# A change to a kernel

A Trainium2 kernel in raw Bass. Each change is traced through the code before it is run; then its result is given, and at the end why.

## The inputs

The reference program's inputs, by name, type and shape:

~~~text
x: float32 [16, 256, 512]
ctx_2048: float32 [16, 256, 512]
g_xattn: float32 [1]
g_ffn: float32 [1]
L0_xattn_ssm_kernel: float32 [32, 512]
L0_xattn_D: float32 [32]
L0_ffn_gate_up_packed: int32 [2816, 64]
L0_ffn_gate_up_scales: float16 [4, 2816]
L0_ffn_down_packed: int32 [512, 176]
L0_ffn_down_scales: float16 [11, 512]
~~~

## The kernel

This version passes the check below. Parts that the changes do not touch are left out, as marked.

~~~python
from contextlib import ExitStack
import concourse.bass as bass
from concourse import mybir
F32 = mybir.dt.float32
F16 = mybir.dt.float16
I32 = mybir.dt.int32
ALU = mybir.AluOpType
ACT = mybir.ActivationFunctionType
AX_X = mybir.AxisListType.X
AX_XY = mybir.AxisListType.XY
RMAX = bass.bass_isa.ReduceOp.max
P = 128
BATCH, CHANNELS, L = 16, 256, 512
HD = 8
HEADS = CHANNELS // HD
LB = L // P
QUAD = 4
ROWS = QUAD * P
INNER = 1408
IC = INNER // P
GU = 2 * IC
HALF = HD * 8
EXT = HALF + 32
PAIRS = 4 * HALF + 32
SLOTS_Z = 5
LN_EPS = 1e-5
RMS_EPS = 1e-6
TB = 2
DB = IC // 2 + 1
SIZES = [2, 2] + [QUAD] * ((HEADS - QUAD) // QUAD)
GROUPS = len(SIZES)
FIRST_HEAD = [sum(SIZES[:g]) for g in range(GROUPS + 1)]
GROUP_OF = [g for g in range(GROUPS) for _ in range(SIZES[g])]
X1_SLOTS = 9
BANKS = 3
TILE_TICKS = 4
STEP_TICKS = 3
TILES = GROUPS * GU
GROUP_TICKS = GU * TILE_TICKS
STEPS = {TILE_TICKS * at + 1 + STEP_TICKS * k: (at // GU, at % GU, k) for at in range(TILES) for k in range(LB)}
SCALED = {}
for _tick in sorted(STEPS):
    if STEPS[_tick][2] < LB - 1:
        SCALED[STEPS[_tick]] = len(SCALED) + 1
TICKS = {}
def place(tick, stage, *what):
    TICKS.setdefault(int(tick), []).append((stage,) + what)
for _at in range(GROUPS * IC):
    _tick = TILE_TICKS * (2 * _at + 1) + 1 + STEP_TICKS * (LB - 1)
    place(_tick, "make_h", _at // IC, _at % IC)
    place(_tick + 1, "h_high", _at // IC, _at % IC)
    place(_tick + 2, "h_low", _at // IC, _at % IC)
HEAD_TICKS = GROUP_TICKS // QUAD
WINDOWS = [None, None, 0, 34] + [GROUP_TICKS * (2 + n // QUAD) - 10 - (QUAD - n % QUAD) * HEAD_TICKS
                                 for n in range(HEADS - QUAD)]
WINDOWS.append(WINDOWS[-1] + HEAD_TICKS)
WINDOW = [(0, "add_attention", -1), (0, "load_taps", 1), (0, "conv", 0, 0, 0), (1, "weigh", 0, 0), (3, "sum", 0, 0), (2, "scale_c", 1),
          (3, "norm_scalars", -1), (4, "normalise", -1), (4, "conv", 0, 1, 0), (5, "conv", 0, 1, 1), (6, "weigh", 0, 1), (7, "sum", 0, 1),
          (6, "turn_c", 1), (1, "load_c", 2), (7, "take_c", 1), (7, "turn_x", -1), (8, "pairs", 1, 0), (8, "x_high", -1),
          (8, "conv", 0, 2, 0), (9, "conv", 0, 2, 1), (9, "x_low", -1), (10, "conv", 0, 2, 2), (10, "pairs", 1, 1),
          (11, "weigh", 0, 2), (12, "sum", 0, 2), (11, "high", 1, 0), (11, "make_q", 1), (12, "low", 1, 0), (13, "high", 1, 1),
          (2, "load_x", 2), (14, "conv", 0, 3, 0), (15, "turn_q", 1), (15, "conv", 0, 3, 1), (16, "take_q", 1),
          (15, "stats", 2), (15, "low", 1, 1), (16, "conv", 0, 3, 2), (17, "conv", 0, 3, 3), (18, "weigh", 0, 3), (19, "sum", 0, 3),
          (18, "scalars", 2), (21, "turn_out", 0)]
for _n in range(2, HEADS + 1):
    _wide = WINDOWS[_n + 1] - WINDOWS[_n] if _n < HEADS else HEAD_TICKS
    for _at, _stage, _shift, *_rest in WINDOW:
        _own = _n + _shift
        if _own < HEADS and (_shift >= 0 or _n > 2):
            place(WINDOWS[_n] + _at * _wide // HEAD_TICKS, _stage, _own, *_rest)
DOWN_CHUNKS = [0, 1, 2, 3, 5, 6, 7, 7, 10, 11, 11]
SQUARE_AT, MEAN_AT, FINISH_AT = 12, 13, 16
def place_down(tick, head, chunks, square, mean, finish):
    for c in range(IC):
        place(tick + chunks[c], "down", head, c)
    place(tick + square, "square_y", head)
    place(tick + mean, "y_scalars", head)
    place(tick + finish, "finish", head)
for _n in range(HEADS - QUAD):
    _g = GROUP_OF[_n]
    _i = _n - FIRST_HEAD[_g] + (0 if _g > 1 else 2 - _g)
    place_down(GROUP_TICKS * (_g + 1) + 8 + HEAD_TICKS * _i, _n, DOWN_CHUNKS, SQUARE_AT, MEAN_AT, FINISH_AT)
for _i in range(QUAD):
    place_down(GROUP_TICKS * GROUPS + 8 + IC * _i, HEADS - QUAD + _i, range(IC), IC, IC + 1, IC + 2)
LAST_TICK = max(TICKS) + 1
GATE_BATCHES = [(0, 2), (2, 2), (4, 2), (6, 2), (8, 2), (10, 1)]
DOWN_BATCHES = [(0, 2), (2, 2), (4, 2)]
MAX_COLS = 2 * 2 * P
GATE_AT = {4: 3, 13: 4, 22: 5}
DOWN_AT = {60: 0, 84: 1, 110: 2}
for _tick, _batch in GATE_AT.items():
    place(_tick, "unpack_gate", _batch)
for _tick, _batch in DOWN_AT.items():
    place(_tick, "unpack_down", _batch)
place(28, "split_scales")
place(32, "store_scales")
place(40, "spread_scales")
DOWN_STEPS = 2 * len(DOWN_BATCHES) + 4
def gate_words(batch):
    first, count = GATE_BATCHES[batch]
    return LB * first * 2 * P // 4, LB * count * 2 * P // 4
def columns(g):
    first = FIRST_HEAD[g] % QUAD
    return slice(first * P, (first + SIZES[g]) * P)
def wait(eng, sem, count):
    if not isinstance(count, int) or count > 0:
        eng.wait_ge(sem, count)
def flamingo_block(nc, x, ctx, g_xattn, g_ffn, taps, skip, gu_packed, gu_scales, dn_packed, dn_scales,
                   identity, out):
    with ExitStack() as es:
        def sb(name, shape, dt):
            return es.enter_context(nc.sbuf_tensor(name, shape, dt))
        def ps(name, shape, dt=F32):
            return es.enter_context(nc.psum_tensor(name, shape, dt))
        def sem(name):
            return es.enter_context(nc.semaphore(name))
        toeplitz = nc.dram_tensor("toeplitz_taps", [HEADS, 2, P + L], F16, kind="Internal").ap()
        tap_scale = nc.dram_tensor("tap_scale", [HEADS + QUAD, 1], F32, kind="Internal").ap()
        dn_rows = nc.dram_tensor("dn_rows", [2, IC, L], F16, kind="Internal").ap()
        w_gu = sb("w_gu", [P, LB, 2 * INNER], F16)
        w_dn = sb("w_dn", [P, 2, IC, L], F16)
        ident = sb("ident", [P, P], F32)
        x_in = sb("x_in", [P, 4, L], F32)
        c_in = sb("c_in", [P, 2, L], F32)
# ... lines 125 to 132 left out
        o_cols = sb("o_cols", [P, 2, LB, P], F32)
# ... lines 134 to 156 left out
        GW = LB * 2 * INNER // 4
        DW = DB * L // 4
        VW = LB * MAX_COLS // 4
        DN = TB * L // 4
# ... lines 161 to 174 left out
        def h_at(g, part, c, rows):
            if g < 2:
                return (first_h, second_h)[g][:, part, c, rows]
            if g % 2 == 0:
                return h_even[:, part, c, rows]
            return (odd_high, odd_low)[part][:, c, rows]
# ... lines 181 to 183 left out
        def col(n):
            return const[:, n:n + 1]
        sums = ps("gate_up", [P, BANKS, ROWS])
        y_sum = ps("y_sum", [P, L])
        conv_banks = [ps("conv", [P, 2, 512]), sums[:, 0:2]]
        def conv_home(head, n):
            return conv_banks[n % 2 if head < 2 else 0]
        def tile_bank(g, tile):
            return sums[:, (g * GU + tile) % BANKS, columns(g)]
        def y_home(head):
            spared = head - (HEADS - QUAD)
            return sums[:, spared - 1, :] if spared > 0 else y_sum[:, :]
        turn_a = ps("turn_a", [P, 512])
        turn_b = ps("turn_b", [P, 512])
        small_in, k_loaded, dn_loaded, scales_in = sem("small_in"), sem("k_loaded"), sem("dn_loaded"), sem("scales_in")
        gu_loaded = [sem(f"gu_loaded{n}") for n in range(2)]
        peaks_turned, peaks_wide = sem("peaks_turned"), sem("peaks_wide")
        x_loaded = [sem(f"x_loaded{n}") for n in range(4)]
        c_loaded = [sem(f"c_loaded{n}") for n in range(2)]
        t_loaded = [sem(f"t_loaded{n}") for n in range(2)]
        factor_loaded = sem("factor_loaded")
        taps_stored, factors_stored, ident_in = sem("taps_stored"), sem("factors_stored"), sem("ident_in")
        stored = [sem(f"stored{n}") for n in range(X1_SLOTS)]
        z_zeroed = sem("z_zeroed")
        zeroed, k_step, w_small, tanh_done = sem("zeroed"), sem("k_step"), sem("w_small"), sem("tanh_done")
        bits_done, w_scaled, scales_split, rows_stored = (
            sem("bits_done"), sem("w_scaled"), sem("scales_split"), sem("rows_stored"))
        step_ready, step_done, step_scaled = sem("step_ready"), sem("step_done"), sem("step_scaled")
        dn_spread = sem("dn_spread")
        c_peak, x_moments, c_clamped, x_aggr, c_pow, var_ready, c_recip = (
            sem("c_peak"), sem("x_moments"), sem("c_clamped"), sem("x_aggr"), sem("c_pow"), sem("var_ready"),
            sem("c_recip"))
        rs_ready, q_scale, q_affine, row_factor = sem("rs_ready"), sem("q_scale"), sem("q_affine"), sem("row_factor")
        c_rows_ready, q_rows_ready, c_turned, q_turned = (
            sem("c_rows_ready"), sem("q_rows_ready"), sem("c_turned"), sem("q_turned"))
        c_cols_ready, q_cols_ready, pairs_ready, pairs_hi, pairs_lo = (
            sem("c_cols_ready"), sem("q_cols_ready"), sem("pairs_ready"), sem("pairs_hi"), sem("pairs_lo"))
        conv_done, z_filled, o_ready = sem("conv_done"), sem("z_filled"), sem("o_ready")
        out_turned, x1_ready, x1_moments, x1_aggr, var2_ready, rs2_ready, xn_affine = (
            sem("out_turned"), sem("x1_ready"), sem("x1_moments"), sem("x1_aggr"), sem("var2_ready"),
            sem("rs2_ready"), sem("xn_affine"))
        xn_rows_ready, xn_turned, xn_hi, xn_lo = (
            sem("xn_rows_ready"), sem("xn_turned"), sem("xn_hi"), sem("xn_lo"))
        gate_done, up_done, silu_done, h_ready, h_hi, h_lo = (
            sem("gate_done"), sem("up_done"), sem("silu_done"), sem("h_ready"), sem("h_hi"), sem("h_lo"))
        y_done, squared, mean_square, y_rs, y_scale, out_ready = (
            sem("y_done"), sem("squared"), sem("mean_square"), sem("y_rs"), sem("y_scale"), sem("out_ready"))
        def small(head, c, n=1):
            return head_small[:, head % 4, c:c + n]
        def spread(ap, step, count):
            a = [list(pair) for pair in ap.ap]
            return bass.AP(tensor=ap.tensor, offset=ap.offset, ap=[a[0], a[1], [step, count], a[2]])
        block = es.enter_context(nc.Block())
        def rows_of(tensor, head, half):
            return tensor[8 * half:8 * half + 8, head * HD:head * HD + HD, :].rearrange("b i l -> i b l")
        def load_x(eng, head):
            wait(eng, x1_ready, head - 3)
            for half in range(2):
                eng.dma_start(x_in[64 * half:64 * half + 64, head % 4, :],
                              rows_of(x, head, half)).then_inc(x_loaded[head % 4], 16)
        @block.sync
        def _(sp):
            def load_c(head):
                wait(sp, c_turned, head - 1)
                for half in range(2):
                    sp.dma_start(c_in[64 * half:64 * half + 64, head % 2, :],
                                 rows_of(ctx, head, half)).then_inc(c_loaded[head % 2], 16)
            def load_taps(head):
                wait(sp, conv_done, (head - 1) * LB)
                first = toeplitz[head:head + 1, 0, 1:1 + L]
                windows = bass.AP(tensor=first.tensor, offset=first.offset, ap=[[1, P], [P + L, 2], [1, L]])
                sp.dma_start(t_in[:, head % 2, :, :], windows).then_inc(t_loaded[head % 2], 16)
            def load_factors():
                first = tap_scale[0:HEADS, 0:1]
                everywhere = bass.AP(tensor=first.tensor, offset=first.offset, ap=[[0, P], [1, HEADS]])
                sp.dma_start(tap_factor[:, :], everywhere).then_inc(factor_loaded, 16)
            def store(head):
                sp.wait_ge(out_ready, head + 1)
                for half in range(2):
                    sp.dma_start(rows_of(out, head, half),
                                 x1[64 * half:64 * half + 64, head % X1_SLOTS, :]).then_inc(stored[head % X1_SLOTS], 16)
            def store_scales():
                sp.wait_ge(scales_split, 5)
                sp.dma_start(dn_rows.rearrange("a g o -> a (g o)").rearrange("a (p c) -> p a c", p=P),
                             scale16[:, :, :]).then_inc(rows_stored, 16)
            def spread_scales():
                sp.wait_ge(rows_stored, 16)
                for part in range(2):
# ... lines 272 to 316 left out
            for n in range(X1_SLOTS):
                sp.wait_ge(stored[n], 32 * len(range(n, HEADS, X1_SLOTS)))
        @block.tensor
        def _(pe):
            turned = {"c": 0, "q": 0, "out": 0, "x": 0}
            def turn(bank, src, done):
                for b in range(LB):
                    mm = pe.transpose(bank[:, P * b:P * b + P], src[:, b], ident[:, :])
                mm.then_inc(done, 1)
            def turn_c(head):
                wait(pe, c_cols_ready, turned["c"] * 2)
                wait(pe, x1_ready, turned["out"])
                pe.wait_ge(c_rows_ready, head + 1)
                turn(turn_a, c_in[:, head % 2, :].rearrange("p (b t) -> p b t", b=LB), c_turned)
                turned["c"] += 1
            def turn_q(head):
                wait(pe, q_cols_ready, turned["q"] * 2)
                wait(pe, xn_lo, turned["x"])
                pe.wait_ge(q_rows_ready, head + 1)
                turn(turn_b, q_rows[:, :].rearrange("p (b t) -> p b t", b=LB), q_turned)
                turned["q"] += 1
            def turn_out(head):
                wait(pe, c_cols_ready, turned["c"] * 2)
                wait(pe, x1_ready, turned["out"])
                pe.wait_ge(o_ready, (head + 1) * LB)
                turn(turn_a, o_cols[:, head % 2], out_turned)
                turned["out"] += 1
            def turn_x(head):
                wait(pe, q_cols_ready, turned["q"] * 2)
                wait(pe, xn_lo, turned["x"])
                pe.wait_ge(xn_rows_ready, head + 1)
                turn(turn_b, xn_rows[:, :].rearrange("p (b t) -> p b t", b=LB), xn_turned)
                turned["x"] += 1
            def conv(head, n, b):
                if b == 0:
                    wait(pe, z_filled, (head * LB + n - (head < 2)) * 3)
                    if n == 0:
                        pe.wait_ge(t_loaded[head % 2], (head // 2 + 1) * 16)
                    if n % 2 == 0:
                        pe.wait_ge(pairs_lo, head * 2 + n // 2 + 1)
                for part, moving in ((0, (pair_hi, pair_lo)), (1, (pair_hi,))):
                    w = t_in[:, head % 2, part, (n - b) * P:(n - b + 1) * P]
                    for m in moving:
                        for half in range(2):
                            mm = pe.matmul(conv_home(head, n)[:, half, 0:PAIRS], w, m[:, head % 2, 2 * b + half, :],
                                           start=(b == 0 and part == 0 and m is pair_hi),
                                           stop=(b == n and part == 1))
                if b == n:
                    mm.then_inc(conv_done, 1)
            def gate_up_step(g, tile, k):
                at = g * GU + tile
                if k > 0:
                    pe.wait_ge(step_scaled, SCALED[g, tile, k - 1])
                else:
                    if tile == 0:
                        pe.wait_ge(xn_lo, FIRST_HEAD[g + 1])
                    if g == 0 and tile % 2 == 0:
                        pe.wait_ge(w_scaled, 1 + [first <= tile // 2 < first + count
                                                  for first, count in GATE_BATCHES].index(True))
                    if at >= BANKS:
                        pe.wait_ge(h_ready if (at - BANKS) % 2 else silu_done, (at - BANKS) // 2 + 1)
                bank = tile_bank(g, tile)
                w = w_gu[:, k, tile * P:(tile + 1) * P]
                pe.matmul(bank, w, xn_cols[:, g % 2, 0, k, columns(g)], start=(k == 0), stop=False,
                          skip_group_check=(k > 0))
                mm = pe.matmul(bank, w, xn_cols[:, g % 2, 1, k, columns(g)], start=False, stop=True,
                               skip_group_check=(k > 0))
                if k < LB - 1:
                    mm.then_inc(step_done, 1)
                elif tile % 2:
                    mm.then_inc(up_done, 1)
                else:
                    mm.then_inc(gate_done, 1)
            def down(head, c):
                g = GROUP_OF[head]
                s = head - FIRST_HEAD[g]
                if c == 0:
                    if head == 0:
                        pe.wait_ge(w_scaled, len(GATE_BATCHES) + DOWN_STEPS)
                    if head <= HEADS - QUAD:
                        wait(pe, out_ready, head)
                    elif head == HEADS - QUAD + 1:
                        pe.wait_ge(silu_done, GROUPS * IC)
                        pe.wait_ge(h_ready, GROUPS * IC)
                if s == 0:
                    pe.wait_ge(h_lo, g * IC + c + 1)
                bank = y_home(head)
                rows = slice(s * P, s * P + P)
                pe.matmul(bank, h_at(g, 0, c, rows), w_dn[:, 0, c, :], start=(c == 0), stop=False)
                pe.matmul(bank, h_at(g, 0, c, rows), w_dn[:, 1, c, :], start=False, stop=False)
                mm = pe.matmul(bank, h_at(g, 1, c, rows), w_dn[:, 0, c, :], start=False, stop=(c == IC - 1))
                if c == IC - 1:
                    mm.then_inc(y_done, 1)
            pe.wait_ge(ident_in, 16)
            turn_c(0)
            turn_q(0)
            turn_c(1)
            for n in range(3):
                for b in range(n + 1):
                    conv(0, n, b)
            turn_q(1)
            for b in range(LB):
                conv(0, 3, b)
            pe.wait_ge(q_cols_ready, 4)
            pe.wait_ge(w_small, 2)
            pe.transpose(turn_b[0:32, 0:P], peaks_at[:, :], ident[:, :]).then_inc(peaks_turned, 1)
            turn_out(0)
            conv(1, 0, 0)
            pe.wait_ge(peaks_wide, 2)
            pe.transpose(turn_b[:, P:P + 32], peaks_row[:, 0:P], ident[0:32, 0:32]).then_inc(peaks_turned, 1)
            conv(1, 1, 0)
            conv(1, 1, 1)
            pe.wait_ge(w_small, 3)
            turn_x(0)
            for b in range(3):
                conv(1, 2, b)
            turn_c(2)
            for b in range(LB):
                conv(1, 3, b)
            turn_q(2)
            turn_out(1)
            turn_x(1)
            for tick in range(LAST_TICK):
                step = STEPS.get(tick)
                if step:
                    gate_up_step(*step)
                for stage, *what in TICKS.get(tick, []):
                    if stage == "conv":
                        conv(*what)
                    elif stage == "turn_c":
                        turn_c(*what)
                    elif stage == "turn_q":
                        turn_q(*what)
                    elif stage == "turn_out":
                        turn_out(*what)
                    elif stage == "turn_x":
                        turn_x(*what)
                    elif stage == "down":
                        down(*what)
        @block.scalar
        def _(act):
            def scale_c(head):
                act.wait_ge(c_recip, head + 1)
                act.activation(c_in[:, head % 2, :], c_in[:, head % 2, :], ACT.Copy,
                               scale=small(head, CREC)).then_inc(c_rows_ready, 1)
            def make_q(head):
                wait(act, q_turned, head)
                act.wait_ge(q_affine, head + 1)
                act.activation(q_rows[:, :], x_in[:, head % 4, :], ACT.Identity, scale=small(head, QS),
                               bias=small(head, QB)).then_inc(q_rows_ready, 1)
            def extend(dst, bank, done, scale):
                src = bank[:, :].rearrange("p (g c) -> p g c", c=HALF)
                act.activation(dst[:, :, 0:HALF], src, ACT.Copy, scale=scale).then_inc(done, 1)
                act.activation(dst[:, :, HALF:EXT], src[:, :, 0:EXT - HALF], ACT.Copy, scale=scale).then_inc(done, 1)
            def take_c(head):
                wait(act, pairs_ready, head * 4)
                act.wait_ge(c_turned, head + 1)
                extend(c_cols, turn_a, c_cols_ready, 32.0)
            def take_q(head):
                wait(act, z_filled, (head - 1) * LB * 3)
                act.wait_ge(q_turned, head + 1)
                extend(q_cols[:, head % 2], turn_b, q_cols_ready, 1.0)
            def pairs_high(head, n):
                if n == 0:
                    wait(act, conv_done, (head - 1) * LB)
                act.wait_ge(pairs_ready, head * 4 + 2 * n + 2)
                act.activation(pair_hi[:, head % 2, 4 * n:4 * n + 4, :], pair32[:, 4 * n:4 * n + 4, :],
                               ACT.Copy).then_inc(pairs_hi, 1)
            def normalise(head):
                wait(act, xn_turned, head)
                act.wait_ge(xn_affine, head + 1)
                act.activation(xn_rows[:, :].rearrange("p (t k m) -> p t k m", t=LB, k=2),
                               x1[:, head % X1_SLOTS, :].rearrange("p (t m k) -> p t k m", t=LB, k=2),
                               ACT.Identity, scale=small(head, RS2),
                               bias=small(head, QB2)).then_inc(xn_rows_ready, 1)
            def x_high(head):
                act.wait_ge(xn_turned, head + 1)
                at = head % QUAD * P
                act.activation(xn_cols[:, GROUP_OF[head] % 2, 0, :, at:at + P],
                               turn_b[:, :].rearrange("p (b r) -> p b r", b=LB), ACT.Copy).then_inc(xn_hi, 1)
            def silu(g, u):
                pair = g * IC + u
                if pair >= 2:
                    act.wait_ge(h_lo, pair - 1)
                act.wait_ge(gate_done, pair + 1)
                act.activation(silu_g[:, pair % 2, columns(g)], tile_bank(g, 2 * u), ACT.Silu,
                               scale=step_scale[:, LB - 1, u:u + 1]).then_inc(silu_done, 1)
            def rescale(g, tile, k):
                u, up = tile // 2, tile % 2
                if g == 0 and tile == 0 and k == 0:
                    act.wait_ge(step_ready, 6)
                act.wait_ge(step_done, SCALED[g, tile, k])
                bank = tile_bank(g, tile)
                act.activation(bank, bank, ACT.Copy,
                               scale=step_scale[:, k, up * IC + u:up * IC + u + 1]).then_inc(step_scaled, 1)
            def h_high(g, u):
                pair = g * IC + u
                if u == 0 and g >= 2:
                    act.wait_ge(y_done, FIRST_HEAD[g - 1])
                act.wait_ge(h_ready, pair + 1)
                act.activation(h_at(g, 0, u, slice(0, SIZES[g] * P)), silu_g[:, pair % 2, columns(g)],
                               ACT.Copy).then_inc(h_hi, 1)
            def square_y(head):
                wait(act, squared, head * 2)
                wait(act, mean_square, head - 1)
                act.wait_ge(y_done, head + 1)
                act.activation(square[:, :], y_home(head), ACT.Square,
                               scale=L ** -0.5, accum_out=tile_small[:, head % 2, 0:1]).then_inc(squared, 2)
            load_x(act, 0)
            act.dma_start(ident[:, :], identity).then_inc(ident_in, 16)
            act.dma_start(gate_scales[:, :, :], gu_scales).then_inc(scales_in, 16)
            act.dma_start(scales[:, :], dn_scales).then_inc(scales_in, 16)
            head_words = gate_words(0)[1]
            act.dma_start(packed_gu[:, 0:head_words], gu_packed[:, 0:head_words]).then_inc(gu_loaded[0], 16)
            scale_c(0)
            take_c(0)
            make_q(0)
            take_q(0)
            scale_c(1)
            pairs_high(0, 0)
            pairs_high(0, 1)
            take_c(1)
            act.dma_start(packed_gu[:, head_words:GW], gu_packed[:, head_words:GW]).then_inc(gu_loaded[1], 16)
            act.dma_start(packed_dn, dn_packed).then_inc(dn_loaded, 16)
            act.wait_ge(small_in, 32)
            act.activation(col(TANH_X), col(TANH_X), ACT.Tanh).then_inc(tanh_done, 1)
            act.activation(col(TANH_F), col(TANH_F), ACT.Tanh).then_inc(tanh_done, 1)
            make_q(1)
            take_q(1)
            pairs_high(1, 0)
            pairs_high(1, 1)
            normalise(0)
            x_high(0)
            scale_c(2)
            make_q(2)
            take_c(2)
            take_q(2)
            pairs_high(2, 0)
            pairs_high(2, 1)
            normalise(1)
            x_high(1)
            for tick in range(LAST_TICK):
                step = STEPS.get(tick)
                if step:
                    g, tile, k = step
                    if k < LB - 1:
                        rescale(g, tile, k)
                    elif tile % 2 == 0:
                        silu(g, tile // 2)
                for stage, *what in TICKS.get(tick, []):
                    if stage == "scale_c":
                        scale_c(*what)
                    elif stage == "make_q":
                        make_q(*what)
                    elif stage == "take_c":
                        take_c(*what)
                    elif stage == "take_q":
                        take_q(*what)
                    elif stage == "high":
                        pairs_high(*what)
                    elif stage == "normalise":
                        normalise(*what)
                    elif stage == "x_high":
                        x_high(*what)
                    elif stage == "square_y":
                        square_y(*what)
# ... lines 583 to 585 left out
        def _(pool):
            def pairs(head, n):
                if n == 0:
                    wait(pool, pairs_hi, head * 2)
                    wait(pool, pairs_lo, head * 2)
                    pool.wait_ge(c_cols_ready, head * 2 + 2)
                g = slice(4 * n, 4 * n + 4)
                first = c_cols[:, g, 0:HALF]
                pool.tensor_tensor(pair32[:, g, 0:4 * HALF].rearrange("p g (d c) -> p g d c", d=4),
                                   spread(first, 0, 4), spread(first, 8, 4), ALU.mult).then_inc(pairs_ready, 1)
                pool.tensor_tensor(pair32[:, g, 4 * HALF:PAIRS], c_cols[:, g, 0:32], c_cols[:, g, 32:64],
                                   ALU.mult).then_inc(pairs_ready, 1)
            def pairs_low(head, n):
                pool.wait_ge(pairs_hi, head * 2 + n + 1)
                g = slice(4 * n, 4 * n + 4)
                pool.tensor_tensor(pair_lo[:, head % 2, g, :], pair32[:, g, :], pair_hi[:, head % 2, g, :],
                                   ALU.subtract).then_inc(pairs_lo, 1)
            def q_scalars(head):
                pool.wait_ge(var_ready, 2 * head + 2)
                pool.tensor_tensor(small(head, RS), small(head, VE), col(MINUS_HALF), ALU.pow).then_inc(rs_ready, 1)
                pool.wait_ge(c_recip, head + 1)
                pool.wait_ge(rs_ready, head + 1)
                pool.tensor_tensor(small(head, QS), small(head, RS), small(head, CPOW), ALU.mult).then_inc(q_scale, 1)
                pool.wait_ge(q_scale, head + 1)
                pool.tensor_tensor(small(head, QB), small(head, NEG), small(head, QS), ALU.mult).then_inc(q_affine, 1)
            def attention_factor(head):
                if head == 0:
                    pool.wait_ge(factor_loaded, 16)
                pool.wait_ge(c_recip, head + 1)
                pool.tensor_tensor(small(head, RF), small(head, CPOW), tap_factor[:, head:head + 1],
                                   ALU.mult).then_inc(row_factor, 1)
            def norm_scalars(head):
                pool.wait_ge(var2_ready, 2 * head + 2)
                pool.tensor_tensor(small(head, RS2), small(head, VE2), col(MINUS_HALF), ALU.pow).then_inc(rs2_ready, 1)
                pool.wait_ge(rs2_ready, head + 1)
                pool.tensor_tensor(small(head, QB2), small(head, NEG2), small(head, RS2), ALU.mult).then_inc(xn_affine, 1)
            def h_low(g, u):
                pair = g * IC + u
                pool.wait_ge(h_hi, pair + 1)
                rows = slice(0, SIZES[g] * P)
                pool.tensor_tensor(h_at(g, 1, u, rows), silu_g[:, pair % 2, columns(g)], h_at(g, 0, u, rows),
                                   ALU.subtract).then_inc(h_lo, 1)
            def y_scalars(head):
                pool.wait_ge(squared, 2 * head + 2)
                pool.tensor_tensor(tile_small[:, head % 2, 1:2], tile_small[:, head % 2, 0:1], col(EPS3),
                                   ALU.add).then_inc(mean_square, 1)
                pool.wait_ge(mean_square, head + 1)
                pool.tensor_tensor(tile_small[:, head % 2, 2:3], tile_small[:, head % 2, 1:2], col(MINUS_HALF),
                                   ALU.pow).then_inc(y_rs, 1)
                wait(pool, out_ready, head - 1)
                pool.wait_ge(y_rs, head + 1)
                pool.tensor_tensor(tile_small[:, head % 2, 3:4], tile_small[:, head % 2, 2:3], col(TANH_F),
                                   ALU.mult).then_inc(y_scale, 1)
# ... lines 639 to 678 left out
        def _(dve):
            def stats(head):
                n = head
                dve.wait_ge(c_loaded[head % 2], (head // 2 + 1) * 32)
                dve.tensor_reduce(small(head, PEAK), c_in[:, head % 2, :], AX_X, ALU.max,
                                  apply_absolute_value=True).then_inc(c_peak, 1)
                dve.wait_ge(x_loaded[head % 4], (head // 4 + 1) * 32)
                dve.bn_stats(bn[:, 0, :], x_in[:, head % 4, :]).then_inc(x_moments, 1)
                dve.wait_ge(x_moments, n + 1)
                dve.wait_ge(c_peak, n + 1)
                dve.tensor_scalar(small(head, PEAK), small(head, PEAK), 2.0 ** -60, None, ALU.max).then_inc(c_clamped, 1)
                dve.bn_aggr(small(head, MEAN, 2), bn[:, 0, :]).then_inc(x_aggr, 1)
                dve.wait_ge(c_clamped, n + 1)
                dve.tensor_scalar(small(head, CPOW).bitcast(I32), small(head, PEAK).bitcast(I32), 0x7F800000, None,
                                  ALU.bitwise_and).then_inc(c_pow, 1)
                dve.wait_ge(x_aggr, n + 1)
                dve.tensor_scalar(small(head, NEG), small(head, MEAN), -1.0, None, ALU.mult).then_inc(var_ready, 1)
                dve.tensor_scalar(small(head, VE), small(head, VAR), LN_EPS, 1024.0, ALU.add, ALU.mult).then_inc(var_ready, 1)
                dve.wait_ge(c_pow, n + 1)
                dve.reciprocal(small(head, CREC), small(head, CPOW)).then_inc(c_recip, 1)
            def weigh(head, n):
                m = head * LB + n
                if n == 0:
                    dve.wait_ge(q_cols_ready, head * 2 + 2)
                wait(dve, o_ready, m - 1)
                dve.wait_ge(conv_done, m + 1)
                conv_bank = conv_home(head, n)
                y = conv_bank[:, :, 0:HALF]
                ql = q_cols[:, head % 2, 2 * n:2 * n + 2, 0:HALF]
                first, second = z[:, n % 2, :, :, 0], z[:, n % 2, :, :, 1]
                dve.tensor_tensor(spread(first[:, :, 0:HALF], 2 * (HALF + 8), 4), spread(y, HALF, 4), spread(ql, 0, 4),
                                  ALU.mult).then_inc(z_filled, 1)
                dve.tensor_tensor(spread(second[:, :, 0:HALF], 2 * HALF, 3),
                                  spread(conv_bank[:, :, HALF:2 * HALF], HALF, 3),
                                  spread(q_cols[:, head % 2, 2 * n:2 * n + 2, 8:8 + HALF], 8, 3),
                                  ALU.mult).then_inc(z_filled, 1)
                dve.tensor_tensor(spread(second[:, :, 3 * HALF:3 * HALF + 32], 2 * 32, 2),
                                  spread(conv_bank[:, :, 4 * HALF:PAIRS], 0, 2),
                                  spread(q_cols[:, head % 2, 2 * n:2 * n + 2, 32:64], 32, 2),
                                  ALU.mult).then_inc(z_filled, 1)
            def sum_terms(head, n):
                m = head * LB + n
                if n == 0:
                    wait(dve, out_turned, head - 1)
                dve.wait_ge(z_filled, 3 * m + 3)
                dve.tensor_reduce(o_cols[:, head % 2, n, :].rearrange("p (g c) -> p g c", g=2),
                                  z[:, n % 2].rearrange("p g (s c) w -> p g c s w", s=SLOTS_Z), AX_XY,
                                  ALU.add).then_inc(o_ready, 1)
            def add_attention(head):
                n = head
                wait(dve, stored[head % X1_SLOTS], head // X1_SLOTS * 32)
                dve.wait_ge(row_factor, n + 1)
                dve.wait_ge(out_turned, n + 1)
                dve.scalar_tensor_tensor(x1[:, head % X1_SLOTS, :], turn_a[:, :], small(head, RF), x_in[:, head % 4, :],
                                         ALU.mult, ALU.add).then_inc(x1_ready, 1)
                dve.wait_ge(x1_ready, n + 1)
                dve.bn_stats(bn[:, 1, :], x1[:, head % X1_SLOTS, :]).then_inc(x1_moments, 1)
                dve.wait_ge(x1_moments, n + 1)
                dve.tensor_copy(small(head, VE2), small(head, VE2))
                dve.bn_aggr(small(head, MEAN2, 2), bn[:, 1, :]).then_inc(x1_aggr, 1)
                dve.wait_ge(x1_aggr, n + 1)
                dve.tensor_scalar(small(head, NEG2), small(head, MEAN2), -1.0, None, ALU.mult).then_inc(var2_ready, 1)
                dve.tensor_scalar(small(head, VE2), small(head, VAR2), LN_EPS, 2.0 ** -16, ALU.add,
                                  ALU.mult).then_inc(var2_ready, 1)
            def x_low(head):
                dve.wait_ge(xn_hi, head + 1)
                at, parity = head % QUAD * P, GROUP_OF[head] % 2
                dve.tensor_tensor(xn_cols[:, parity, 1, :, at:at + P],
                                  turn_b[:, :].rearrange("p (b r) -> p b r", b=LB),
                                  xn_cols[:, parity, 0, :, at:at + P], ALU.subtract).then_inc(xn_lo, 1)
            def make_h(g, u):
                pair = g * IC + u
                dve.wait_ge(up_done, pair + 1)
                dve.wait_ge(silu_done, pair + 1)
                rows = silu_g[:, pair % 2, columns(g)]
                dve.scalar_tensor_tensor(rows, tile_bank(g, 2 * u + 1), step_scale[:, LB - 1, IC + u:IC + u + 1], rows,
                                         ALU.mult, ALU.mult).then_inc(h_ready, 1)
            def finish(head):
                dve.wait_ge(y_scale, head + 1)
                rows = x1[:, head % X1_SLOTS, :]
                dve.scalar_tensor_tensor(rows, y_home(head), tile_small[:, head % 2, 3:4], rows, ALU.mult,
                                         ALU.add).then_inc(out_ready, 1)
# ... lines 761 to 789 left out
            def gate_weights(batch):
                first, count = GATE_BATCHES[batch]
                at, n = gate_words(batch)
                dve.wait_ge(gu_loaded[batch > 0], 16)
                if batch > 0:
                    dve.wait_ge(w_scaled, batch)
                words, size, sign = packed_gu[:, at:at + n], sizes[0][:, 0:n], signs[0][:, 0:n]
                dve.tensor_scalar(words[64:P], words[64:P], 4, None, ALU.logical_shift_right).then_inc(bits_done, 1)
                dve.wait_ge(bits_done, bits[0] + 1)
                dve.tensor_scalar(size, words, 0x07070707, None, ALU.bitwise_and).then_inc(bits_done, 1)
                dve.tensor_scalar(sign, words, 3, 0x40404040, ALU.logical_shift_left,
                                  ALU.bitwise_and).then_inc(bits_done, 1)
                dve.wait_ge(bits_done, bits[0] + 3)
                dve.tensor_tensor(size, size, sign, ALU.bitwise_or).then_inc(bits_done, 1)
                dve.wait_ge(bits_done, bits[0] + 4)
                half = count * P // 2
                for late in range(2):
                    start = first * P + late * half
                    dve.tensor_scalar(gate_words_out[:, :, start:start + half], size.rearrange("p (b j) -> p b j", b=LB),
                                      1 if late else 9, -0x71FF7200, ALU.logical_shift_left,
                                      ALU.bitwise_and).then_inc(bits_done, 1)
                bits[0] += 6
                dve.wait_ge(bits_done, bits[0])
                cols = slice(first * 2 * P, (first + count) * 2 * P)
                dve.tensor_scalar(w_gu[:, :, cols], w_gu[:, :, cols], 2.0 ** 14, None, ALU.mult).then_inc(w_scaled, 1)
            def down_weights(batch):
# ... lines 816 to 824 left out
                for part in range(2):
# ... lines 826 to 832 left out
                    if last:
                        for k in range(2):
                            rows = slice(64 * k, 64 * k + 64)
                            dve.tensor_tensor(w_dn[rows, part, IC - 1, :], values[rows, 1, k, :],
                                              dn_scale[rows, part, DB - 1, :], ALU.mult).then_inc(w_scaled, 1)
            def split_scales():
                normed, rest, scaled = (scale_parts[:, n, :] for n in (0, 1, 2))
                dve.tensor_scalar(normed, scales[:, :], col(NORM_D), None, ALU.mult).then_inc(scales_split, 1)
# ... lines 841 to 870 left out
            dve.tensor_tensor(kp_split[:, 1, :], kp[:, :], kp_split[:, 0, :], ALU.subtract).then_inc(k_step, 1)
            stats(1)
            dve.wait_ge(scales_in, 32)
            dve.tensor_reduce(peaks_at[:, 0:1], gate_scales[:, :, :], AX_XY, ALU.max,
                              apply_absolute_value=True).then_inc(w_small, 1)
            dve.tensor_reduce(peaks_at[:, 1:2], scales[:, :], AX_X, ALU.max, apply_absolute_value=True).then_inc(w_small, 1)
            gate_weights(0)
            dve.wait_ge(z_zeroed, 1)
            weigh(0, 0)
            sum_terms(0, 0)
            dve.wait_ge(tanh_done, 2)
            dve.tensor_scalar(k_small[:, 3:4], k_small[:, 4:5], const[0:HEADS, TANH_X:TANH_X + 1], 2.0 ** -10, ALU.mult,
                              ALU.mult).then_inc(k_step, 1)
            weigh(0, 1)
            sum_terms(0, 1)
            dve.tensor_scalar(gate_zeros[:, :, :], gate_scales[:, :, :], 0.0, 2.0 ** -64, ALU.is_equal,
                              ALU.mult).then_inc(step_ready, 1)
            weigh(0, 2)
            sum_terms(0, 2)
            dve.wait_ge(step_ready, 1)
            dve.tensor_tensor(gate_s[:, :, :], gate_scales[:, :, :], gate_zeros[:, :, :], ALU.add).then_inc(step_ready, 1)
            weigh(0, 3)
            sum_terms(0, 3)
            dve.wait_ge(step_ready, 2)
            dve.reciprocal(gate_zeros[:, 0:LB - 1, :], gate_s[:, 1:LB, :]).then_inc(step_ready, 1)
            dve.wait_ge(peaks_turned, 1)
            dve.tensor_reduce(peaks_row[:, P:P + 1], turn_b[0:32, 0:P], AX_X, ALU.max).then_inc(peaks_wide, 1)
            dve.wait_ge(step_ready, 3)
            dve.tensor_tensor(step_scale[:, 0:LB - 1, :], gate_s[:, 0:LB - 1, :], gate_zeros[:, 0:LB - 1, :],
                              ALU.mult).then_inc(step_ready, 1)
            dve.wait_ge(peaks_wide, 1)
            wide = peaks_row[:, P:P + 1]
            wide = bass.AP(tensor=wide.tensor, offset=wide.offset, ap=[list(wide.ap[0]), [0, P]])
            dve.tensor_copy(peaks_row[:, 0:P], wide).then_inc(peaks_wide, 1)
            dve.tensor_scalar(step_scale[:, LB - 1, 0:IC], gate_s[:, LB - 1, 0:IC], 2.0 ** -8, None,
                              ALU.mult).then_inc(step_ready, 1)
            add_attention(0)
            peaks, powers, recips = (const[:, n:n + 2] for n in (PEAK_W, POW_W, REC_W))
            dve.wait_ge(peaks_turned, 2)
            dve.tensor_scalar(peaks, turn_b[:, P:P + 2], 2.0 ** -24, None, ALU.max).then_inc(w_small, 1)
            weigh(1, 0)
            stats(2)
            sum_terms(1, 0)
            dve.wait_ge(w_small, 3)
            dve.tensor_scalar(powers.bitcast(I32), peaks.bitcast(I32), 0x7F800000, None,
                              ALU.bitwise_and).then_inc(w_small, 1)
            dve.wait_ge(w_small, 4)
            dve.reciprocal(recips, powers).then_inc(w_small, 1)
            weigh(1, 1)
            sum_terms(1, 1)
            dve.wait_ge(w_small, 5)
            dve.tensor_scalar(col(NORM_D), col(REC_D), 2.0 ** 14, None, ALU.mult).then_inc(w_small, 1)
            dve.tensor_scalar(col(H_S), col(REC_W), col(REC_W), 2.0 ** -18, ALU.mult, ALU.mult).then_inc(w_small, 1)
            dve.tensor_scalar(col(INV), col(REC_W), col(REC_W), col(REC_D), ALU.mult, ALU.mult).then_inc(w_small, 1)
            x_low(0)
            dve.wait_ge(w_small, 8)
            dve.tensor_scalar(col(INV2), col(INV), 2.0 ** -10, None, ALU.mult).then_inc(w_small, 1)
            dve.tensor_scalar(step_scale[:, LB - 1, IC:GU], gate_s[:, LB - 1, IC:GU], col(H_S), None,
                              ALU.mult).then_inc(step_ready, 1)
            weigh(1, 2)
            sum_terms(1, 2)
            dve.wait_ge(w_small, 9)
            dve.tensor_scalar(col(EPS3), col(INV2), col(INV2), RMS_EPS, ALU.mult, ALU.mult).then_inc(w_small, 1)
            weigh(1, 3)
            sum_terms(1, 3)
            add_attention(1)
            gate_weights(1)
            x_low(1)
            gate_weights(2)
            stats(3)
            dve.wait_ge(w_small, 10)
            for tick in range(LAST_TICK):
                for stage, *what in TICKS.get(tick, []):
                    if stage == "make_h":
                        make_h(*what)
                    elif stage == "weigh":
                        weigh(*what)
                    elif stage == "sum":
                        sum_terms(*what)
                    elif stage == "add_attention":
                        add_attention(*what)
# ... lines 952 to 963 left out
def kernel(x, ctx_2048, g_xattn, g_ffn, L0_xattn_ssm_kernel, L0_xattn_D, L0_ffn_gate_up_packed, L0_ffn_gate_up_scales,
# ... lines 965 to 972 left out
    def byte_columns(words):
        return np.ascontiguousarray(words).view(np.uint8).T
    def interleaved(columns):
        half = columns.shape[-1] // 2
        return np.stack([columns[..., :half], columns[..., half:]], axis=-1).reshape(columns.shape)
# ... lines 978 to 985 left out
    def packed_words(columns):
        return np.ascontiguousarray(columns).view(np.int32)
# ... lines 988 to 1003 left out
    aps = [nc.dram_tensor(n, a.shape, mybir.dt.from_np(a.dtype), kind="ExternalInput").ap() for n, a in arrays.items()]
    out = nc.dram_tensor("out", (BATCH, CHANNELS, L), F32, kind="ExternalOutput").ap()
# ... lines 1006 to 1009 left out
~~~

## The check

Each version is built for the chip and then run in the instruction-level simulator with its race detector on. The run must end, and the outputs must be finite and agree with the reference within bounds. A version can fail by a data race, a semaphore race, a deadlock, NaN or inf, wrong values, a read of memory that it has not written, or a refusal by the build. The simulator fills memory that was never written with NaN and refuses most reads of bytes that still belong to an earlier tile.

## Change 1, to the kernel above

~~~diff
--- before.py
+++ after.py
@@ -32,6 +32,7 @@
 FIRST_HEAD = [sum(SIZES[:g]) for g in range(GROUPS + 1)]
 GROUP_OF = [g for g in range(GROUPS) for _ in range(SIZES[g])]
 X1_SLOTS = 9
+EARLY = 4
 BANKS = 3
 TILE_TICKS = 4
 STEP_TICKS = 3
@@ -66,6 +67,8 @@
     _wide = WINDOWS[_n + 1] - WINDOWS[_n] if _n < HEADS else HEAD_TICKS
     for _at, _stage, _shift, *_rest in WINDOW:
         _own = _n + _shift
+        if _own < EARLY and _stage == "sum":
+            _stage = "gather"
         if _own < HEADS and (_shift >= 0 or _n > 2):
             place(WINDOWS[_n] + _at * _wide // HEAD_TICKS, _stage, _own, *_rest)
 DOWN_CHUNKS = [0, 1, 2, 3, 5, 6, 7, 7, 10, 11, 11]
@@ -87,14 +90,14 @@
 DOWN_BATCHES = [(0, 2), (2, 2), (4, 2)]
 MAX_COLS = 2 * 2 * P
 GATE_AT = {4: 3, 13: 4, 22: 5}
-DOWN_AT = {60: 0, 84: 1, 110: 2}
+DOWN_AT = {40: 0, 56: 1, 72: 2}
 for _tick, _batch in GATE_AT.items():
     place(_tick, "unpack_gate", _batch)
 for _tick, _batch in DOWN_AT.items():
     place(_tick, "unpack_down", _batch)
-place(28, "split_scales")
-place(32, "store_scales")
-place(40, "spread_scales")
+place(14, "split_scales")
+place(18, "store_scales")
+place(26, "spread_scales")
 DOWN_STEPS = 2 * len(DOWN_BATCHES) + 4
 def gate_words(batch):
     first, count = GATE_BATCHES[batch]
@@ -218,7 +221,7 @@
             sem("c_rows_ready"), sem("q_rows_ready"), sem("c_turned"), sem("q_turned"))
         c_cols_ready, q_cols_ready, pairs_ready, pairs_hi, pairs_lo = (
             sem("c_cols_ready"), sem("q_cols_ready"), sem("pairs_ready"), sem("pairs_hi"), sem("pairs_lo"))
-        conv_done, z_filled, o_ready = sem("conv_done"), sem("z_filled"), sem("o_ready")
+        conv_done, z_filled, gathered, o_ready = sem("conv_done"), sem("z_filled"), sem("gathered"), sem("o_ready")
         out_turned, x1_ready, x1_moments, x1_aggr, var2_ready, rs2_ready, xn_affine = (
             sem("out_turned"), sem("x1_ready"), sem("x1_moments"), sem("x1_aggr"), sem("var2_ready"),
             sem("rs2_ready"), sem("xn_affine"))
@@ -341,6 +344,15 @@
                 pe.wait_ge(o_ready, (head + 1) * LB)
                 turn(turn_a, o_cols[:, head % 2], out_turned)
                 turned["out"] += 1
+            def gather(head, n):
+                m = head * LB + n
+                wait(pe, o_ready, m)
+                pe.wait_ge(z_filled, (m + 1) * 3)
+                terms = [(s, w) for s in range(SLOTS_Z) for w in range(2) if (s, w) != (SLOTS_Z - 1, 1)]
+                for at, (s, w) in enumerate(terms):
+                    mm = pe.matmul(y_sum[:, n * P:n * P + P], ident[:, :], z[:, n % 2, :, s * HALF:s * HALF + HALF, w],
+                                   start=(at == 0), stop=(at == len(terms) - 1))
+                mm.then_inc(gathered, 1)
             def turn_x(head):
                 wait(pe, q_cols_ready, turned["q"] * 2)
                 wait(pe, xn_lo, turned["x"])
@@ -393,6 +405,7 @@
                 if c == 0:
                     if head == 0:
                         pe.wait_ge(w_scaled, len(GATE_BATCHES) + DOWN_STEPS)
+                        pe.wait_ge(o_ready, EARLY * LB)
                     if head <= HEADS - QUAD:
                         wait(pe, out_ready, head)
                     elif head == HEADS - QUAD + 1:
@@ -411,29 +424,39 @@
             turn_c(0)
             turn_q(0)
             turn_c(1)
-            for n in range(3):
-                for b in range(n + 1):
-                    conv(0, n, b)
+            conv(0, 0, 0)
+            conv(0, 1, 0)
+            conv(0, 1, 1)
+            gather(0, 0)
+            for b in range(3):
+                conv(0, 2, b)
             turn_q(1)
+            gather(0, 1)
             for b in range(LB):
                 conv(0, 3, b)
             pe.wait_ge(q_cols_ready, 4)
             pe.wait_ge(w_small, 2)
             pe.transpose(turn_b[0:32, 0:P], peaks_at[:, :], ident[:, :]).then_inc(peaks_turned, 1)
-            turn_out(0)
+            gather(0, 2)
+            gather(0, 3)
             conv(1, 0, 0)
             pe.wait_ge(peaks_wide, 2)
             pe.transpose(turn_b[:, P:P + 32], peaks_row[:, 0:P], ident[0:32, 0:32]).then_inc(peaks_turned, 1)
+            turn_out(0)
             conv(1, 1, 0)
             conv(1, 1, 1)
+            gather(1, 0)
+            for b in range(3):
+                conv(1, 2, b)
+            gather(1, 1)
+            turn_c(2)
             pe.wait_ge(w_small, 3)
             turn_x(0)
-            for b in range(3):
-                conv(1, 2, b)
-            turn_c(2)
             for b in range(LB):
                 conv(1, 3, b)
+            gather(1, 2)
             turn_q(2)
+            gather(1, 3)
             turn_out(1)
             turn_x(1)
             for tick in range(LAST_TICK):
@@ -449,6 +472,8 @@
                         turn_q(*what)
                     elif stage == "turn_out":
                         turn_out(*what)
+                    elif stage == "gather":
+                        gather(*what)
                     elif stage == "turn_x":
                         turn_x(*what)
                     elif stage == "down":
@@ -522,6 +547,11 @@
                 act.wait_ge(y_done, head + 1)
                 act.activation(square[:, :], y_home(head), ACT.Square,
                                scale=L ** -0.5, accum_out=tile_small[:, head % 2, 0:1]).then_inc(squared, 2)
+            def take_sums(head, n):
+                if n == 0:
+                    wait(act, out_turned, head - 1)
+                act.wait_ge(gathered, head * LB + n + 1)
+                act.activation(o_cols[:, head % 2, n, :], y_sum[:, n * P:n * P + P], ACT.Copy).then_inc(o_ready, 1)
             load_x(act, 0)
             act.dma_start(ident[:, :], identity).then_inc(ident_in, 16)
             act.dma_start(gate_scales[:, :, :], gu_scales).then_inc(scales_in, 16)
@@ -542,16 +572,24 @@
             act.activation(col(TANH_X), col(TANH_X), ACT.Tanh).then_inc(tanh_done, 1)
             act.activation(col(TANH_F), col(TANH_F), ACT.Tanh).then_inc(tanh_done, 1)
             make_q(1)
+            take_sums(0, 0)
             take_q(1)
+            take_sums(0, 1)
             pairs_high(1, 0)
             pairs_high(1, 1)
-            normalise(0)
-            x_high(0)
+            take_sums(0, 2)
+            take_sums(0, 3)
             scale_c(2)
             make_q(2)
+            take_sums(1, 0)
+            normalise(0)
+            take_sums(1, 1)
             take_c(2)
+            x_high(0)
+            pairs_high(2, 0)
+            take_sums(1, 2)
             take_q(2)
-            pairs_high(2, 0)
+            take_sums(1, 3)
             pairs_high(2, 1)
             normalise(1)
             x_high(1)
@@ -564,7 +602,9 @@
                     elif tile % 2 == 0:
                         silu(g, tile // 2)
                 for stage, *what in TICKS.get(tick, []):
-                    if stage == "scale_c":
+                    if stage == "gather":
+                        take_sums(*what)
+                    elif stage == "scale_c":
                         scale_c(*what)
                     elif stage == "make_q":
                         make_q(*what)
@@ -877,20 +917,16 @@
             gate_weights(0)
             dve.wait_ge(z_zeroed, 1)
             weigh(0, 0)
-            sum_terms(0, 0)
             dve.wait_ge(tanh_done, 2)
             dve.tensor_scalar(k_small[:, 3:4], k_small[:, 4:5], const[0:HEADS, TANH_X:TANH_X + 1], 2.0 ** -10, ALU.mult,
                               ALU.mult).then_inc(k_step, 1)
             weigh(0, 1)
-            sum_terms(0, 1)
             dve.tensor_scalar(gate_zeros[:, :, :], gate_scales[:, :, :], 0.0, 2.0 ** -64, ALU.is_equal,
                               ALU.mult).then_inc(step_ready, 1)
             weigh(0, 2)
-            sum_terms(0, 2)
             dve.wait_ge(step_ready, 1)
             dve.tensor_tensor(gate_s[:, :, :], gate_scales[:, :, :], gate_zeros[:, :, :], ALU.add).then_inc(step_ready, 1)
             weigh(0, 3)
-            sum_terms(0, 3)
             dve.wait_ge(step_ready, 2)
             dve.reciprocal(gate_zeros[:, 0:LB - 1, :], gate_s[:, 1:LB, :]).then_inc(step_ready, 1)
             dve.wait_ge(peaks_turned, 1)
@@ -910,14 +946,12 @@
             dve.tensor_scalar(peaks, turn_b[:, P:P + 2], 2.0 ** -24, None, ALU.max).then_inc(w_small, 1)
             weigh(1, 0)
             stats(2)
-            sum_terms(1, 0)
             dve.wait_ge(w_small, 3)
             dve.tensor_scalar(powers.bitcast(I32), peaks.bitcast(I32), 0x7F800000, None,
                               ALU.bitwise_and).then_inc(w_small, 1)
             dve.wait_ge(w_small, 4)
             dve.reciprocal(recips, powers).then_inc(w_small, 1)
             weigh(1, 1)
-            sum_terms(1, 1)
             dve.wait_ge(w_small, 5)
             dve.tensor_scalar(col(NORM_D), col(REC_D), 2.0 ** 14, None, ALU.mult).then_inc(w_small, 1)
             dve.tensor_scalar(col(H_S), col(REC_W), col(REC_W), 2.0 ** -18, ALU.mult, ALU.mult).then_inc(w_small, 1)
@@ -928,11 +962,9 @@
             dve.tensor_scalar(step_scale[:, LB - 1, IC:GU], gate_s[:, LB - 1, IC:GU], col(H_S), None,
                               ALU.mult).then_inc(step_ready, 1)
             weigh(1, 2)
-            sum_terms(1, 2)
             dve.wait_ge(w_small, 9)
             dve.tensor_scalar(col(EPS3), col(INV2), col(INV2), RMS_EPS, ALU.mult, ALU.mult).then_inc(w_small, 1)
             weigh(1, 3)
-            sum_terms(1, 3)
             add_attention(1)
             gate_weights(1)
             x_low(1)
~~~

### Trace

1. The hunks, in the diff's order.
- `EARLY = 4`; in the window loop, "sum" becomes "gather" for heads 2 and 3.
- `DOWN_AT` moves from 60/84/110 to 40/56/72; split, store and spread of the down scales move from 28/32/40 to 14/18/26.
- New semaphore `gathered`.
- PE `gather(head, n)`: nine matmuls of `ident` and z into `y_sum[:, n*P:n*P+P]`.
- `down(0, 0)` gains `pe.wait_ge(o_ready, EARLY * LB)`, that is 16.
- The PE prologue is reordered: eight gathers enter, `turn_out(0)` moves after the second peaks transpose, `turn_c(2)` moves ahead of `turn_x(0)`. PE dispatches "gather".
- ACT `take_sums` copies `y_sum` to `o_cols` and increments `o_ready`; eight calls enter a reordered prologue, and ACT dispatches "gather".
- DVE loses eight `sum_terms` calls.

2. Does the gather compute the same sum? z is indexed `[:, n % 2, g, column, w]` with 5*64 = 320 columns. The first product writes w=0 at columns 72d..72d+63 for d=0..3, so 0..279 with gaps. The second writes w=1 at 0..191, the third at 192..223 and 224..255. Slot 4 of w=1 (256..319) is never written by `weigh`, so it holds only the zeros under `z_zeroed`; dropping `(4, 1)` loses nothing. The remaining nine terms go through an identity stationary operand, and the output order (g, c) matches `o_cols[:, head % 2, n, :]`. The same sum results.

3. Are the operands legal? The output is 128 fp32 columns, a quarter of the one-bank `y_sum`. `ident` is F32; z's dtype is in the left-out lines, so a dtype mismatch cannot be settled there. The moving operand has free dims 2x64 with a step of two elements, and takes its partitions from dim 0. The Trainium skill does not say whether the builder insists on equal rank of output and moving operand; the element counts agree, 128 and 128. ACT reading PSUM and writing SBUF is allowed by the skill's "PSUM — Partial Sum Buffer" page.

4. Can the `start=True` of one gather harm another column block of the bank? The same page says such a matmul clears the written-bits of the whole bank, not its data. Each gather ends its nine-term group before the next starts, and earlier column blocks need no more accumulation. Harmless.

5. Can PE write `y_sum` while ACT reads it? `gather` m waits `o_ready >= m`, and ACT adds the m-th count on completing the copy of m-1. For m=0 there is no reader; for m=5 the wait is 5; for m=15 it is 15. `down(0, 0)` waits 16, after the last copy. The bank conflict is closed by these waits.

6. Is z safe on reuse? `weigh(head, n)` waits `o_ready >= m-1`. At m=2 that is 1, after `take_sums(0,0)`, itself after `gathered >= 1`, after PE's reads. At m=15 it is 14, covering m=13 in the same slot. `gather` waits `z_filled >= 3(m+1)`, and DVE took `z_zeroed` before that, so the zeros are ordered too.

7. Is `o_cols` safe? `take_sums(head, 0)` waits `out_turned >= head-1`: head 2 waits 1, so `turn_out(0)` has finished with slot 0. Head 4's `sum_terms` waits 3, after `turn_out(2)`.

8. `o_ready` now has two incrementers: ACT for 1..16, DVE from 17. `weigh(4,0)` alone only waits for 15. Could DVE's `sum_terms(4,0)` supply count 16 before ACT does? In window 4, `add_attention(3)` is at offset 0 and the sum at offset 3. It waits `out_turned >= 4`, and `turn_out(3)` on PE waits `o_ready >= 16`. Hence all ACT counts precede DVE's first one. No semaphore race here.

9. Prologue on paper. `gather(0,0)` needs z_filled 3 from `weigh(0,0)`, which needs conv_done 1. ACT does `make_q(1)` then `take_sums(0,0)`; PE has `turn_q(1)` after the gather, so `take_q(1)` follows. `gather(0,1)` needs o_ready 1 and z_filled 6; tanh precedes on ACT. `weigh(0,2)` needs o_ready 1, `weigh(0,3)` needs 2. `gather(0,3)` needs o_ready 3, behind `pairs_high(1,1)`, which needs pairs_ready 8 from Pool. Pool's issue order is left out; its `pairs(1,*)` asks only pairs_hi 2, pairs_lo 2, c_cols_ready 4, all met by then.

10. Next: `conv(1,0,0)` needs z_filled 9. The second peaks transpose needs peaks_wide 2, which DVE reaches before `add_attention(0)`; then `turn_out(0)` takes o_ready 4. `gather(1,0)` needs z_filled 15; `weigh(1,0)` follows `add_attention(0)`. ACT's `scale_c(2)` needs `stats(2)`, just after `weigh(1,0)`; `take_sums(1,0)` gives o_ready 5 for `gather(1,1)`. Then `normalise(0)`, `take_sums(1,1)`, PE `turn_c(2)` (x1_ready 1), ACT `take_c(2)`, PE `turn_x(0)`, ACT `x_high(0)`, DVE `x_low(0)`, `weigh(1,2)` needing o_ready 5. `gather(1,2)` needs 6, and `take_sums(1,2)` comes before `take_q(2)`, so PE's `turn_q(2)` and `gather(1,3)` (o_ready 7) advance. `turn_out(1)` needs 8. No printed cycle.

11. Do the reorderings disturb `turn_a` and `turn_b`? `turn_c(2)` waits x1_ready 1 after `turn_out(0)`; `turn_out(1)` waits c_cols_ready 6. `turn_x(0)` still follows `w_small >= 3`, when DVE has read the peaks; `turn_q(2)` waits xn_lo 1. All covered.

12. Removed DVE sums took waits along. In the shared `sums` banks, the first gate step waits xn_lo 2; `x_low(1)` follows `add_attention(1)`, whose out_turned 2 descends from o_ready 8 and z_filled 24. The last conv-bank read is therefore finished.

13. Main loop: in windows 2 and 3, weigh precedes gather on ticks (window 2 width 34: ticks 1 and 4; then 9 and 10). ACT's copy waits on a PE gather of the same tick, and neither engine's earlier gate step depends on it. The last gather, head 3, lies before tick 78; `down(0)` starts at 140.

14. Scales moved early: split at 14 now precedes gate batch 5 at 22, so spread at 26 is no longer ordered after that batch through `rows_stored`. Should `dn_scale` share bytes with the gate words, a race would follow; the views and the rest of `split_scales`, `spread_scales` and the unpack are left out. The printed counts stay in order: batches 3, 4, 5 before down at 40, and w_scaled totals are unchanged.

15. Forecast: passing. The riskiest new access is PE rewriting `y_sum` under ACT's reads, closed by `wait(pe, o_ready, m)` and the added wait for 16 in `down`. The remaining doubt is the hidden buffer sharing of step 14 and, less, the unseen dtype and Pool order.

Verdict before the run: it passes the check (chance of passing: 77 in 100).

### Result

The version passed the check.

## Why change 1 passed

A near version failed with a data race:

~~~text
PsumBankConflict: PSUM bank conflict (core 0): PE WRITE(y_sum) and the earlier Activation READ(y_sum) both use PSUM bank 3, partitions 0-31, and nothing orders them: the earlier instruction is Activation instruction #23 and engine PE is only synchronized with Activation instructions through #22.
Prior Instruction I-7251 : ACT Activation wait:S[gathered]>=1 out=[dt.float32@o_cols_set:[[1024, 128], [1, 128]]] in=[dt.float32@y_sum_set:[[512, 128], [1, 128]], 0, 1, 0] func=ActivationFunctionType.Copy  update:S[o_ready]++1
[cut]
~~~

From that version to this one:

~~~diff
--- before.py
+++ after.py
@@ -347,5 +347,5 @@
             def gather(head, n):
                 m = head * LB + n
-                wait(pe, o_ready, m - LB + 1)
+                wait(pe, o_ready, m)
                 pe.wait_ge(z_filled, (m + 1) * 3)
                 terms = [(s, w) for s in range(SLOTS_Z) for w in range(2) if (s, w) != (SLOTS_Z - 1, 1)]
~~~

The place where this could most easily break is bank sharing. All gathers write `y_sum[:, n * P:n * P + P]`, four column blocks of one 2 KiB PSUM bank, while `take_sums` reads the previous block on the Activation engine. The columns are disjoint but the bank is not. The Trainium skill's PSUM page supplies the rule: two engines must not touch one bank and 32-partition quadrant at once, even at disjoint columns.

The line that keeps this right is `wait(pe, o_ready, m)`: gather m starts only after copies 0 to m-1 have incremented `o_ready`.

The near version had `wait(pe, o_ready, m - LB + 1)`, which is m-3. That covers the copy of the same column block four gathers earlier, not the neighbours. `z_filled` brings in copies up to m-2, because `weigh` waits for `o_ready` at m-1. At m = 1 neither wait orders copy m-1.

The message names that kind of pair: a PE write and an Activation read of `y_sum`, the read waiting on `gathered` at 1 or more. It is likely `gather(0, 1)` against `take_sums(0, 0)`: the near wait is -2, so `wait` emits nothing. Counting DMA starts, `make_q(1)` is Activation instruction 22 and the copy is 23, matching "only synchronized with Activation instructions through #22".

At the end, `pe.wait_ge(o_ready, EARLY * LB)` holds `down(0, 0)` behind all 16 copies.

On a chip. No chip run of this version is shown, and a pass in the simulator leaves that open.

The trace in hindsight. The forecast was right. Step 5 decided it: it ran `o_ready >= m` at m = 0, 5 and 15 and the wait for 16 in `down`, and the near version's message confirms that this wait is what orders the bank.

Step 3 left z's dtype open and step 9 the order of the Pool stream; step 14 left open shared bytes between the down scales and gate batch 5. Those rested on left-out lines. The pass settles them for this build and simulator run only. Step 10's "No printed cycle" also leans on the hidden Pool order, since `take_sums(1, 2)` stands behind `pairs_high(2, 0)`.

To carry over. When partial results of several matmul groups share one PSUM bank and another engine drains them, check that each new group waits for every earlier drain of the bank, not just the drain of its own columns.
